# A change to a kernel

A Trainium2 kernel in raw Bass. Each change is traced through the code before it is run; then its result is given, and at the end why.

## The inputs

From the reference program:

~~~python
kernel_name = 'mk_gnn_ffn_d4_gnn_r32_64c004'
~~~

The reference program's inputs, by name, type and shape:

~~~text
x: float32 [3125, 256]
src: int32 [50000]
dst: int32 [50000]
edge_attr_4: float32 [50000, 4]
edge_attr_8: float32 [50000, 8]
L0_gnn_W: float32 [256, 256]
L0_gnn_a: float32 [512]
L0_ffn_router_w: float32 [32, 256]
L0_ffn_router_b: float32 [32]
L0_ffn_W1: float32 [32, 256, 64]
L0_ffn_b1: float32 [32, 64]
L0_ffn_W2: float32 [32, 64, 256]
L0_ffn_b2: float32 [32, 256]
L1_gnn_w1_s: float32 [64, 64]
L1_gnn_w1_v: float32 [64, 64]
L1_gnn_wsc_s: float32 [64, 64]
L1_gnn_wsc_v: float32 [64, 64]
L1_gnn_w2_s: float32 [128, 64]
L1_gnn_w2_v: float32 [128, 64]
L1_gnn_fc_w1: float32 [8, 64]
L1_gnn_fc_w2: float32 [64, 64]
L1_gnn_fc_w3: float32 [64, 256]
L1_gnn_g_s: float32 [64]
L1_gnn_g_v: float32 [64]
L1_ffn_router_w1: float32 [256, 128]
L1_ffn_router_b1: float32 [128]
L1_ffn_router_w2: float32 [128, 6]
L1_ffn_router_b2: float32 [6]
L1_ffn_expert_w1: float32 [6, 256, 256]
L1_ffn_expert_b1: float32 [6, 256]
L1_ffn_expert_w2: float32 [6, 256, 256]
L1_ffn_expert_b2: float32 [6, 256]
L1_ffn_expert_w3: float32 [6, 256, 256]
L1_ffn_expert_b3: float32 [6, 256]
L2_gnn_Wq: float32 [256, 256]
L2_gnn_bq: float32 [256]
L2_gnn_Wk: float32 [256, 256]
L2_gnn_bk: float32 [256]
L2_gnn_Wv: float32 [256, 256]
L2_gnn_bv: float32 [256]
L2_gnn_Wo: float32 [256, 256]
L2_gnn_bo: float32 [256]
L2_gnn_W1: float32 [256, 512]
L2_gnn_b1: float32 [512]
L2_gnn_W2: float32 [512, 256]
L2_gnn_b2: float32 [256]
L2_gnn_g1: float32 [256]
L2_gnn_be1: float32 [256]
L2_gnn_g2: float32 [256]
L2_gnn_be2: float32 [256]
L2_ffn_Wr: float32 [256, 8]
L2_ffn_br: float32 [8]
L2_ffn_W1: float32 [8, 256, 256]
L2_ffn_b1: float32 [8, 256]
L2_ffn_g1: float32 [8, 256]
L2_ffn_be1: float32 [8, 256]
L2_ffn_m1: float32 [8, 256]
L2_ffn_v1: float32 [8, 256]
L2_ffn_W2: float32 [8, 256, 256]
L2_ffn_b2: float32 [8, 256]
L2_ffn_g2: float32 [8, 256]
L2_ffn_be2: float32 [8, 256]
L2_ffn_m2: float32 [8, 256]
L2_ffn_v2: float32 [8, 256]
L2_ffn_Wo: float32 [8, 256, 256]
L2_ffn_bo: float32 [8, 256]
L3_gnn_W: float32 [4, 256, 64]
L3_gnn_att: float32 [4, 128]
L3_ffn_router_w: float32 [8, 256]
L3_ffn_w1: float32 [8, 256, 256]
L3_ffn_b1: float32 [8, 256]
L3_ffn_w2: float32 [8, 256, 256]
L3_ffn_b2: float32 [8, 256]
~~~

## The kernel

This version passes the check below. Parts that the changes do not touch are left out, as marked.

~~~python
from collections import namedtuple
from contextlib import ExitStack
import concourse.bass as bass
from concourse import mybir
FP = mybir.dt.float32
BF = mybir.dt.bfloat16
F16 = mybir.dt.float16
I32 = mybir.dt.int32
U32 = mybir.dt.uint32
ALU = mybir.AluOpType
ACT = mybir.ActivationFunctionType
AX = mybir.AxisListType
# ... lines 13 to 21 left out
G = 4
EP_ = 128 * EC
PIECE = 56
NSLOT = 58
NOBODY = -1.0e30
NG = NC // G
NH = NC // 2
SG = CS // G
TAIL = NN - (NT - 1) * 128
Stage = namedtuple("Stage", "pe dve act pool sp")
class Marks:
    def __init__(self, sem, base, n, step):
        self.sem, self.base, self.n, self.step = sem, base, n, step
    def at(self, i):
        return self.sem, self.base + (i + 1) * self.step
# ... lines 37 to 41 left out
        self.marks = marks
    def sem(self, i):
        return self.marks[i % len(self.marks)].sem
    def at(self, i):
        return self.marks[i % len(self.marks)].at(i // len(self.marks))
# ... lines 47 to 51 left out
        self.sem, self.n = sem, 0
    def up(self):
        self.n += 1
        return self.sem
    def now(self):
        return self.sem, self.n
def due(i, lag, n):
    return [i - lag] if 0 <= i - lag < n else []
def build(nc, A, out, stop=8):
    ctx = ExitStack()
    with ctx:
        def sb(name, shape, dt=FP):
            return ctx.enter_context(nc.sbuf_tensor(name, shape, dt))
        def dram(name, shape, dt=FP):
            return nc.dram_tensor(name, shape, dt).ap()
        counted = {}
        def marks(name, n, step=1):
# ... lines 69 to 75 left out
        P, V, S, Q = [Own(ctx.enter_context(nc.semaphore(f"own_{n}"))) for n in ("pe", "dve", "act", "pool")]
# ... lines 77 to 83 left out
        iotai = sb("iotai", [128, 128], I32)
# ... lines 85 to 93 left out
        TTR = sb("TTR", [1, 64], I32)
# ... lines 95 to 102 left out
        EARLY = 2 * PIECE * 12 + EC + 2 * CS
        bigt = sb("bigt", [128, BIG + EARLY])
        ATTR = bigt[:, BIG:BIG + 2 * PIECE * 12].rearrange("p (b c f) -> p b c f", b=2, f=12)
        APOS = bigt[:, BIG + 2 * PIECE * 12:BIG + EARLY - 2 * CS].bitcast(I32)
# ... lines 107 to 109 left out
        def region(shape, dt=FP):
# ... lines 111 to 117 left out
            if dt != FP:
# ... lines 119 to 121 left out
            elif len(shape) == 4:
                a = a.rearrange("p (a b c) -> p a b c", a=shape[1], b=shape[2])
            elif len(shape) == 5:
                a = a.rearrange("p (a b c d) -> p a b c d", a=shape[1], b=shape[2], c=shape[3])
            return a
        PB = [ctx.enter_context(nc.psum_tensor(f"PB{i}", [128, 512], FP)) for i in range(8)]
# ... lines 128 to 137 left out
        def tile_of(e, tag, table, i, keys=NT):
            if tag not in regs:
                regs[tag] = [e.alloc_register(f"{tag}_{j}") for j in range(2)]
# ... lines 141 to 143 left out
        def tiles_of(e, tag, table, i):
            if tag not in regs:
                regs[tag] = [[e.alloc_register(f"{tag}_{j}{h}") for h in range(2)] for j in range(2)]
# ... lines 147 to 155 left out
        def setup():
            icr = XNT[:, 0, 256:768].bitcast(I32).rearrange("p (b l) -> p b l", b=4)
            ici = XNT[:, 1, NP_ - NC:NP_].bitcast(I32)
            def pool(e):
                e.memset(ident[:, :], 0.0)
                e.memset(tri[:, :], 1.0)
                e.memset(padf[:, :], 1.0).then_inc(Q.up(), 1)
                e.wait_ge(*Q.now())
                e.affine_select(out=ident[:, :], in_=ident[:, :], compare_op=ALU.not_equal, fill=1.0,
                                base=0, pattern=[[-1, 128]], channel_multiplier=1)
                e.affine_select(out=tri[:, :], in_=tri[:, :], compare_op=ALU.is_gt, fill=0.0,
                                base=0, pattern=[[1, 128]], channel_multiplier=-1)
                e.affine_select(out=padf[:, :], in_=padf[:, :], compare_op=ALU.is_ge, fill=0.0,
                                base=-TAIL, pattern=[[0, 1]], channel_multiplier=1)
                e.iota(iotai[:, :], pattern=[[1, 128]], base=0, channel_multiplier=0)
                e.iota(icr, pattern=[[110, 4], [0, 128]], base=-220, channel_multiplier=1)
                e.iota(ici, pattern=[[1, NC]], base=0, channel_multiplier=0).then_inc(made.sem, 1)
                e.wait_ge(*consts.last)
            def dve(e):
# ... lines 175 to 181 left out
                e.tensor_copy(iota[:, :], iotai[:, :])
# ... lines 183 to 185 left out
                e.tensor_copy(iotab[:, :], iotai[:, :])
# ... lines 187 to 247 left out
                e.tensor_tensor(B, B, tot, ALU.add).then_inc(V.up(), 1)
                for c0, c1 in halves:
                    s, o = sc[:, :, c0:c1], oh[:, :, c0:c1]
                    e.wait_ge(*V.now())
                    e.tensor_tensor(s, s, B.unsqueeze(2).to_broadcast([128, E, c1 - c0]), ALU.add).then_inc(V.up(), 1)
                    e.wait_ge(*V.now())
                    e.tensor_tensor(s, s, o, ALU.mult).then_inc(V.up(), 1)
                    e.wait_ge(*V.now())
                    e.tensor_reduce(W[:, c0:c1], s.rearrange("p a b -> p b a"), axis=AX.X, op=ALU.add).then_inc(V.up(), 1)
                    e.wait_ge(*V.now())
                    e.tensor_copy(pos[:, c0:c1], W[:, c0:c1]).then_inc(placed.sem, 1)
                if then:
                    e.wait_ge(*placed.last)
                    then(e)
                e.memset(ta, 0.0).then_inc(V.up(), 1)
                for t in range(1, E):
                    e.wait_ge(*V.now())
                    e.scalar_tensor_tensor(out=ta, in0=iotan[:, 0:ntt], scalar=nch[:, t:t + 1], in1=ta,
                                           op0=ALU.is_ge, op1=ALU.add).then_inc(V.up(), 1)
                e.wait_ge(*V.now())
                e.tensor_copy(table[0:1, 0:ntt], ta[0:1, :]).then_inc(tiled.sem, 1)
            def pe(e):
                e.wait_ge(*key_counts.last)
                e.matmul(PB[0][:, 0:E], tri[:, :], cnt, start=True, stop=True)
                e.matmul(PB[1][:, 0:E], ones[:, :], cnt, start=True, stop=True).then_inc(key_totals.sem, 1)
            return pos, placed, tiled, ta, dve, pe
        PIECES = -(-EC // PIECE)
        recs_out = [marks(f"recs_out{h}", EC // PIECE // 2 + 1 - h * (PIECES % 2), 16 * PIECE) for h in range(2)]
        attr_first = marks("attr_first", 2, 16)
        attr_in = [marks(f"attr_in{h}", len(range(h, PIECES, 2)) - 1, 16) for h in range(2)]
        recs_next = [0, 0]
        def recs_at(piece):
            m = recs_out[piece % 2]
            return m.sem, m.base + 16 * sum(min(EC, q * PIECE + PIECE) - q * PIECE for q in range(piece % 2, piece + 1, 2))
        def rec_at(c):
            m, piece = recs_out[c // PIECE % 2], c // PIECE
            return m.sem, m.base + 16 * (sum(PIECE for q in range(piece % 2, piece, 2)) + c % PIECE + 1)
        def attr_load(e, piece, landed):
            c0, c1 = piece * PIECE, min(EC, piece * PIECE + PIECE)
            e.dma_start(ATTR[:, piece % 2, 0:c1 - c0, :], A["attr12"].rearrange(
                "(p c) f -> p c f", p=128)[:, c0:c1, :]).then_inc(landed.sem, 16)
        def attr_scatters(e, n):
            recs_next[1] = recs_next[0]
            for c in range(recs_next[0], min(EC, recs_next[0] + n)):
                piece, k = divmod(c, PIECE)
                if c == 0:
                    e.wait_ge(*attr_first.last)
                elif k == 0 and piece > 1:
                    e.wait_ge(*attr_in[piece % 2].at(piece // 2 - 1))
                if k == PIECE // 2 and 0 < piece < PIECES - 1:
# ... lines 298 to 304 stand in the diff
                recs_next[0] = c + 1
        bn = {}
        late = {}
        def tile_stats(e, t):
            if t == 0:
                late["layer"] = late.get("layer", -1) + 1
            head = late.get(("head", late["layer"]))
            e.bn_stats(out=stats[:, t, :], in_=X[:, t, :]).then_inc(V.up(), 1)
            bn[t] = V.now()
            if t:
                e.wait_ge(*bn[t - 1])
                m = e.bn_aggr(out=mv[:, t - 1, :], in_=stats[:, t - 1, :])
                if head and t % 5 == 0:
                    m.then_inc(head.norm.moments.sem, 1)
                else:
                    m.then_inc(V.up(), 1)
            if head and t >= head.LAG:
                head.dve_normal(e, t - head.LAG)
        class Norm:
            def __init__(self, parts=1):
                self.moments = marks("moments", parts)
                self.deviations = marks("deviations", parts)
                self.made = 0
            def dve_last(self, e):
                e.wait_ge(*bn[NT - 1])
                e.bn_aggr(out=mv[:, NT - 1, :], in_=stats[:, NT - 1, :]).then_inc(self.moments.sem, 1)
                self.dve_rstd(e)
# ... lines 332 to 415 left out
        class Sort:
            def __init__(self, K, O, bits, chunks, key, other, banks, picks, depth, batch, rows):
# ... lines 418 to 425 left out
                self.T, self.LO, self.HI, self.LW, self.W = [region([128, EC]) for _ in range(5)]
                self.N2 = region([128, EC, 2])
                self.ti, self.tj = [region([128, EC], I32) for _ in range(2)]
# ... lines 429 to 439 left out
                self.pi, self.pj = [region([128, chunks], I32) for _ in range(2)]
# ... lines 441 to 686 left out
        def l0_gnn():
            K, O = [region([128, EC], I32) for _ in range(2)]
# ... lines 689 to 692 left out
            base = cur[0]
# ... lines 694 to 760 left out
            def pool_sort(e):
                e.memset(UNIT, 0.0)
                e.memset(TRI2, 0.0).then_inc(Q.up(), 1)
                e.wait_ge(*Q.now())
# ... lines 765 to 768 left out
                e.memset(SEL, 0.0).then_inc(Q.up(), 1)
                e.wait_ge(*Q.now())
                e.affine_select(out=SEL, in_=SEL, compare_op=ALU.not_equal, fill=1.0, base=0,
                                pattern=[[1, NT], [0, 128]], channel_multiplier=-1).then_inc(Q.up(), 1)
                e.wait_ge(*Q.now())
                e.affine_select(out=SEL, in_=SEL, compare_op=ALU.not_equal, fill=1.0, base=32,
# ... lines 775 to 777 left out
                for c in range(190):
                    if c >= 16:
                        e.wait_ge(*sort_s.moved.at(2 * (c - 16)))
                    attr_scatters(e, 1)
# ... lines 782 to 835 left out
            cur[0] = base
            GB, OB, TB, EB = 8, 9, 3, 4
            ACC = region([128, NT, 259])
            Gt = region([128, GB, G, 258])
            OH = xflat[:, 0:OB * 512].rearrange("p (b g n) -> p b g n", b=OB, g=G)
            OHT = xflat[:, OB * 512:(OB + TB) * 512].rearrange("p (b n) -> p b n", b=TB)
            msg = region([128, 2, G, 259])
            lg = region([128, EB, G])
            lr = region([128, EB, G])
            ev = region([128, EB, G])
            rs = region([128, NT])
            MOVES, FIRST = 5, 26
            sort_d = Sort(O, K, 8, NC, DK[:, :], DO[:, :], (5, 6, (5, 6), (5, 6)), (SEL, UNIT, TRI2), 10, MOVES, False)
            gathered = ring("gathered", GB, SG, G)
            onehot = marks("onehot", SG)
            oh_turned = marks("oh_turned", SG)
            oht_kept = marks("oht_kept", SG)
            edge_key = marks("edge_key", SG)
            logit = marks("logit", SG)
            leaked = marks("logged", SG)
            weight = marks("weight", SG)
            weighed = marks("weighed", SG, 2)
            summed = marks("summed", SG, 2)
            added = marks("added", SG, 2)
            rowsums = marks("rowsums", 1)
            scaled = marks("scaled", NT)
            x_done = marks("x_done", NT)
            cleared = marks("cleared", 1)
            def half(m, hh):
                return m.sem, m.base + hh + 1
            def landed(g, n):
                m = gathered.marks[g % GB]
                return m.sem, m.base + 16 * (G * (g // GB) + n)
            def pool_edges(e):
                e.wait_ge(*sort_s.records.last)
                e.wait_ge(*zeroed.last)
                for end in tab_out.ends:
                    e.wait_ge(*end)
                for g in range(SG):
                    for j in range(G):
                        if g >= GB and j % 2 == 0:
                            e.wait_ge(*half(weighed, 2 * (g - GB) + j // 2))
# ... lines 878 to 886 stand in the diff
                        ).then_inc(gathered.sem(g), 16)
            def pe_dst(e, i):
                for t in range(NT):
                    if i == 1 + t // 4:
                        sort_d.pe_count(e, t)
                if i == 8:
                    sort_d.pe_blocks(e)
                if i == 9:
                    sort_d.pe_table(e)
                for t in range(NT):
                    if i == 11 + t // 2:
                        sort_d.pe_rank(e, t)
                for c in range(MOVES * (i - FIRST - 1), MOVES * (i - FIRST)):
                    if 0 <= c < EC:
                        sort_d.pe_move(e, c)
            def act_dst(e, i):
                for c in range(MOVES * (i - FIRST), MOVES * (i - FIRST + 1)):
                    if 0 <= c < EC:
                        sort_d.act_move(e, c)
            def dve_dst(e, i):
                if i == 0:
                    sort_d.dve_keys(e)
                for t in range(NT):
                    if i == t // 4:
                        sort_d.dve_tile(e, t)
                if i == 8:
                    sort_d.dve_blocks(e)
# ... lines 914 to 954 left out
            def act_edges(e):
                e.wait_ge(*cleared.last)
                for i in range(SG + 10):
                    for g in due(i, 8, SG):
                        e.wait_ge(*gathered.at(g))
# ... lines 960 to 962 left out
                        for j in range(G):
                            m = e.activation(msg[:, g % 2, j, 0:258], Gt[:, g % GB, j, :], ACT.Copy,
# ... lines 965 to 979 left out
            def dve_edges(e):
# ... lines 981 to 986 left out
                for i in range(SG + 10):
# ... lines 988 to 993 left out
                    for g in due(i, 5, SG):
                        e.wait_ge(*edge_key.at(g))
                        e.wait_ge(*gathered.at(g))
                        e.tensor_tensor(lg[:, g % EB, :], PB[2][:, 0:G], Gt[:, g % GB, :, 256],
# ... lines 998 to 1044 left out
        class LinearRouter:
# ... lines 1046 to 1062 left out
            def pe(self, e, turns):
                E = self.E
# ... lines 1065 to 1078 left out
            def dve(self, e, lgt):
                E = self.E
# ... lines 1081 to 1227 left out
        def routed(begun, E, K, NS, dims, W, B, columns, func, router, choose, keep=False, fine=None, last=False,
# ... lines 1229 to 1245 left out
            T = region([128, K * NT])
# ... lines 1247 to 1257 left out
            experts = marks("weights", sum(max(1, dims[l] // 128) + 1 for l in range(nl)), 16)
# ... lines 1259 to 1263 left out
            pos, placed, tiled, _, rank_dve, rank_pe = rank(T, K * NT, E, TTR, NS, 7)
# ... lines 1265 to 1272 left out
            rows_out = marks("x_away", 5, 16) if direct else marks("rows_out", NT, 16)
            kept = marks("kept", 1 if keep else 0)
            fetched = ring("gathered" if direct else "rec_in", NB, NS)
# ... lines 1276 to 1282 left out
            stored = ring("gathered" if direct else "rec_in", YB, NS, first=NB)
            returned = ring("rec_in", 5, 5, 2) if direct else ring("gathered", 4, NT)
            x_done = marks("x_done", NT, K)
            def x_at(n):
                return x_done.sem, x_done.base + n + 1
            def halves(l):
                return max(1, dims[l] // 128)
            def results_back(e, k):
                if keep:
                    e.wait_ge(*kept.last)
                e.wait_ge(*rows_out.last)
# ... lines 1294 to 1299 left out
            def sp(e):
# ... lines 1301 to 1306 left out
                for l in range(nl):
# ... lines 1308 to 1313 left out
                    elif folded:
# ... lines 1315 to 1318 left out
                if direct:
                    for h in range(5):
                        e.wait_ge(*turns.rows.at(5 * h + 4))
                        e.dma_start(YTAB[640 * h:640 * h + 640, :].rearrange("(t p) d -> p t d", p=128),
                                    xs[:, 5 * h:5 * h + 5, :]).then_inc(rows_out.sem, 16)
                    results_back(e, 0)
                else:
                    e.wait_ge(*rows_out.last)
# ... lines 1327 to 1480 left out
                            e.wait_ge(*x_at(n - 1))
                        if K == 1:
                            e.tensor_tensor(X[:, t, :], X[:, t, :], xs[:, n % 4, :], ALU.add).then_inc(x_done.sem, 1)
                        else:
                            e.scalar_tensor_tensor(out=X[:, t, :], in0=back[k][:, t, :], scalar=rw[:, k, t:t + 1],
                                                   in1=X[:, t, :], op0=ALU.mult, op1=ALU.add).then_inc(x_done.sem, 1)
                    if not last:
                        e.wait_ge(*x_done.at(t))
                        tile_stats(e, t)
            def pool(e):
                if direct:
                    e.wait_ge(*begun.last)
                    inverse.pool(e)
                    e.wait_ge(*inverse.found.last)
                    e.wait_ge(*rows_out.last)
                    for i in range(NS + 2 * top_l + 4):
                        for s in due(i, 2 * top_l + 4, NS):
                            e.wait_ge(*made.at(s))
                            e.indirect_dma_start(
                                out=OUTS, out_offset=bass.IndirectOffsetOnAxis(ap=inverse.to[:, s:s + 1].bitcast(U32), axis=0),
                                in_=yo[:, s % YB, :], in_offset=None).then_inc(stored.sem(s), 16)
                        for s in due(i, 0, NS):
                            if s >= NB:
                                e.wait_ge(*flipped.at(s - NB))
                            e.indirect_dma_start(
                                out=xin[:, s % NB, :], out_offset=None, in_=YTAB,
                                in_offset=bass.IndirectOffsetOnAxis(ap=inverse.source[:, s:s + 1].bitcast(U32), axis=0),
                            ).then_inc(fetched.sem(s), 16)
                    return
                attr_scatters(e, 78)
                e.wait_ge(*begun.last)
                e.wait_ge(*turns.rows.last)
# ... lines 1513 to 1519 stand in the diff
                        in_=xs[:, t, :], in_offset=None).then_inc(rows_out.sem, 16)
                attr_scatters(e, 78)
                e.wait_ge(*rows_out.last)
                for end in stored.ends:
                    e.wait_ge(*end)
                for t in range(NT):
                    if t >= 4:
                        e.wait_ge(*x_at(t - 4))
                    e.indirect_dma_start(
                        out=xs[:, t % 4, :], out_offset=None, in_=OUTS[0:NS * 128, :],
                        in_offset=bass.IndirectOffsetOnAxis(ap=pos[:, t:t + 1].bitcast(U32), axis=0),
                    ).then_inc(returned.sem(t), 16)
            return Stage(pe, dve, act, pool, sp), x_done
        class Inverse:
            STEP = 5
            def __init__(self, n, NS, pos, spare):
                self.n, self.NS, self.pos = n, NS, pos
                self.li = region([128, n], I32)
                self.ci = region([128, n], I32)
                self.lane = region([128, n], BF)
                self.chunk = region([128, n], BF)
                self.column = region([128, n], BF)
                self.lanes = region([128, n, 128], BF) if spare is None else spare.bitcast(BF).rearrange("p (c l) -> p c l", c=n)
                self.where = region([128, n, 2, NS], BF)
                self.own = region([128, 1])
                self.owni = region([128, 1], I32)
                self.both = region([128, 2 * NS])
                self.row = region([128, NS])
                self.none = region([128, NS])
                self.late = region([128, NS])
                self.spare = region([128, NS])
# ... lines 1551 to 1559 left out
            def pool(self, e):
                e.iota(self.owni, pattern=[[0, 1]], base=0, channel_multiplier=1).then_inc(self.numbered.sem, 1)
# ... lines 1562 to 1623 left out
        def l1_gnn(begun):
# ... lines 1625 to 1635 left out
            base = cur[0]
# ... lines 1637 to 1646 left out
            cur[0] = base
            GB, OB, RB = 5, 3, 12
            AT = region([128, RB, G, 12])
            Gt = region([128, GB, G, 256])
# ... lines 1651 to 1661 left out
            gathered = ring("gathered", GB, SG, G)
# ... lines 1663 to 1677 left out
            cur[0] = base
# ... lines 1679 to 1694 left out
            def half(m, n):
                return m.sem, m.base + n + 1
            def parts(ap):
                return ap[:, 0:64], ap[:, 64:256].rearrange("p (u d) -> p d u", d=3)
            def sp(e):
                e.wait_ge(*begun.last)
                e.wait_ge(*blanks.last)
                for W, ws, wv in ((Wy, "L1_gnn_w1_s", "L1_gnn_w1_v"), (Ws, "L1_gnn_wsc_s", "L1_gnn_wsc_v")):
                    for i in range(4):
                        h, k = i % 2, i // 2
                        e.dma_start(W[64 * h:64 * h + 64, k, 64 * h:64 * h + 64],
                                    A[ws if i == 0 else wv]).then_inc(weights.sem, 16)
                e.dma_start(w2s, A["L1_gnn_w2_s"]).then_inc(weights.sem, 16)
                e.dma_start(w2v, A["L1_gnn_w2_v"]).then_inc(weights.sem, 16)
                for h in range(2):
                    e.dma_start(f1[8 * h:8 * h + 8, 64 * h:64 * h + 64], A["L1_gnn_fc_w1"]).then_inc(weights.sem, 16)
                    e.dma_start(f2[64 * h:64 * h + 64, 64 * h:64 * h + 64], A["L1_gnn_fc_w2"]).then_inc(weights.sem, 16)
                    e.dma_start(f3[64 * h:64 * h + 64, :], A["L1_gnn_w3o"]).then_inc(weights.sem, 16)
                e.dma_start(gb, A["L1_gnn_g"][0, :].partition_broadcast(128)).then_inc(weights.sem, 16)
                for t in range(NT):
                    e.wait_ge(*y_kept.at(t))
                    e.dma_start(YTAB[t * 128:(t + 1) * 128, :], hb[:, t % 4, :]).then_inc(tab_out.sem(t), 16)
                for end in tab_out.ends:
                    e.wait_ge(*end)
                for h in range(2):
                    e.wait_ge(*recs_at(PIECES - 1 - h))
                for g in range(SG):
                    if g >= RB:
# ... lines 1723 to 1728 stand in the diff
                for end in tab_out.ends:
                    e.wait_ge(*end)
                for i in range(SG + 7):
                    for g in due(i, 2, SG):
                        e.wait_ge(*rec_in.at(g))
                        if g >= 2:
                            e.wait_ge(*at_turned.at(g - 2))
                        e.tensor_copy(cat[:, g % 2], AT[:, g % RB, :, 4:12].rearrange(
                            "p (h j) f -> p j h f", h=2)).then_inc(packed.sem, 1)
                    for g in due(i, 7, SG):
                        if g >= GB:
# ... lines 1740 to 1748 stand in the diff
                            ).then_inc(gathered.sem(g), 16)
            def pe(e):
                e.wait_ge(*begun.last)
                turns.pe(e)
                e.wait_ge(*wy.last)
                for t in range(NT):
                    e.wait_ge(*turns.xnt.at(t))
                    if t >= 2:
                        e.wait_ge(*y_kept.at(t - 2))
                    for k in range(2):
                        m = e.matmul(PB[2 + t % 2][:, k * 128:(k + 1) * 128], XNT[:, k, t * 128:(t + 1) * 128], Wy[:, k, :],
                                     start=True, stop=True)
                    m.then_inc(projected.sem, 1)
                e.wait_ge(*y_kept.last)
                for i in range(SG + 13):
                    for g in due(i, 12, SG):
                        e.wait_ge(*product.at(g))
                        e.wait_ge(*spread.at(g))
                        e.wait_ge(*onehot.at(g))
                        for h in range(2):
                            n = 2 * g + h
                            if n >= 3:
                                e.wait_ge(*half(added, n - 3))
                            for j in (2 * h, 2 * h + 1):
                                m = e.matmul(PB[5 + n % 3][:, :], OH[:, g % OB, j, :], M[:, g % 3, j, :],
                                             start=(j == 2 * h), stop=(j == 2 * h + 1))
                            m.then_inc(summed.sem, 1)
# ... lines 1776 to 1896 left out
            def dve(e):
# ... lines 1898 to 1919 left out
                for i in range(SG + 13):
# ... lines 1921 to 1929 left out
                    for g in due(i, 11, SG):
                        w, y, mm_, r, tb = Wt[:, g % 3], Gt[:, g % GB], M[:, g % 3], AT[:, g % RB], tB[:, g % 2]
# ... lines 1932 to 1936 left out
                        e.wait_ge(*gathered.at(g))
# ... lines 1938 to 1991 left out
        class Attention:
            H, R = 2, 8
            def __init__(self, ACC, OB, TB, lags, banks, own):
# ... lines 1995 to 2012 left out
                self.rest = region([128, C, 4])
# ... lines 2014 to 2069 left out
            def act_weighed(self, n):
                m = self.weighed3
                return m.sem, m.base + (2 - self.own) * (n // 2) + n // 2 + (n % 2 + 1 if self.own == 1 else 1)
# ... lines 2073 to 2106 left out
            def dve(self, e, logits, values, v_in):
                L, R, S = self.lags, self.R, self.S
                for i in range(NH + L.add + 1):
# ... lines 2110 to 2114 left out
                    for s in turn(i, L.split, R, S):
# ... lines 2116 to 2119 left out
                        e.tensor_tensor(self.rest[:, 0:n], self.BK[:, 0:4 * n].rearrange("p (c h) -> p c h", h=4),
# ... lines 2121 to 2133 left out
                    for s in turn(i, L.split, R, S):
                        n = self.columns(s)
                        e.wait_ge(*self.middle.at(s))
                        e.tensor_tensor(self.PC[:, s % 2, 0:n, 8:12], self.rest[:, 0:n], self.PC[:, s % 2, 0:n, 4:8],
                                        ALU.subtract).then_inc(self.low.sem, 1)
                    for s in turn(i, L.top, R, S):
                        n = self.columns(s)
                        e.wait_ge(*self.max_high.at(s))
                        e.tensor_tensor(self.rest[:, 0:n], self.nodes(self.MX[:, s % 2], s).rearrange("p h c -> p c h"),
                                        self.MXP[:, s % 2, 0:n, 0:4], ALU.subtract).then_inc(self.max_rested.sem, 1)
                    for g in turn(i, L.msg, 2, NG):
                        s = self.set_of(g)
                        e.wait_ge(*self.weight.at(s))
                        for landed in v_in(2 * g):
                            e.wait_ge(*landed)
# ... lines 2149 to 2156 left out
                    for s in turn(i, L.top, R, S):
                        n = self.columns(s)
                        e.wait_ge(*self.max_middle.at(s))
                        e.tensor_tensor(self.MXP[:, s % 2, 0:n, 8:12], self.rest[:, 0:n], self.MXP[:, s % 2, 0:n, 4:8],
# ... lines 2161 to 2262 left out
            def pe(self, e, edge_side):
                L, R, S, C = self.lags, self.R, self.S, self.C
# ... lines 2265 to 2308 left out
            def act(self, e, values, v_in):
                L, R, S = self.lags, self.R, self.S
                e.wait_ge(*self.prepared.last)
                for i in range(NH + L.add + 1):
# ... lines 2313 to 2327 left out
                    for n in turn(i, L.msg, 1, NH):
# ... lines 2329 to 2335 left out
                        for landed in v_in(n):
                            e.wait_ge(*landed)
# ... lines 2338 to 2345 left out
                    for s in turn(i, L.split, R, S):
                        n = self.columns(s)
                        e.wait_ge(*self.rested.at(s))
                        e.activation(self.PC[:, s % 2, 0:n, 4:8], self.rest[:, 0:n], ACT.Copy).then_inc(self.middle.sem, 1)
                    for s in turn(i, L.top, R, S):
                        n = self.columns(s)
                        e.wait_ge(*self.maxima.at(s))
                        if s >= 2:
                            e.wait_ge(*self.edge_max.at(s - 2))
                        e.activation(self.MXP[:, s % 2, 0:n, 0:4], self.nodes(self.MX[:, s % 2], s).rearrange("p h c -> p c h"),
                                     ACT.Copy).then_inc(self.max_high.sem, 1)
                        e.wait_ge(*self.drop.at(s))
                        if s >= 2:
                            e.wait_ge(*self.added.at(R * (s - 2)))
                        e.activation(self.fs[:, s % 2, :], self.fall, ACT.Exp).then_inc(self.shrink.sem, 1)
                        e.wait_ge(*self.max_rested.at(s))
                        e.activation(self.MXP[:, s % 2, 0:n, 4:8], self.rest[:, 0:n], ACT.Copy).then_inc(self.max_middle.sem, 1)
                    for s in turn(i, L.shift, R, S):
                        n = self.columns(s)
                        e.wait_ge(*self.shifted.at(s))
                        if s >= 2:
                            last = self.halves(s - 2)[-1] // 2
                            e.wait_ge(*self.weighed.at(last))
                            e.wait_ge(*self.weighed3.at(last))
                        e.activation(self.W[:, s % 2, 0:n], self.LOG[:, s % 2, 0:n], ACT.Exp).then_inc(self.weight.sem, 1)
        def gather_rows(e, dst, table, n, landed):
            g = n // 2
            for j in (n % 2 * 2, n % 2 * 2 + 1):
                e.indirect_dma_start(
                    out=dst[:, j, :], out_offset=None, in_=table,
                    in_offset=bass.IndirectOffsetOnAxis(ap=DO[:, g * G + j:g * G + j + 1].bitcast(U32), axis=0),
                ).then_inc(landed, 16)
        def l2_gnn(begun):
            room[0] = BIG + EARLY
            Q3 = region([128, 3, NT, D], BF)
            cols = region([128, 4, 2])
            mean = region([128, NT])
            dev = region([128, NT])
            drop = region([128, NT])
            ACC = region([128, NT, 260])
            after = cur[0]
            KVB, OWN = 9, 6
            SIDE, READ, SUM, AHEAD = 6, 8, 9, 5
            att = Attention(ACC, 12, 10, Lags(oh=1, turn=3, oht=4, side=SIDE, tl=16, scan=16, back=17, split=17, node=18, top=19,
                                              edge=20, shift=20, msg=21, total=23, add=24), (3, 7), 1)
            base = cur[0]
            rows = region([128, OWN, G, 516])
            more = X.rearrange("p t d -> p (t d)")[:, 0:3 * G * 516].rearrange("p (b g n) -> p b g n", b=3, g=G)
            pr_ = xflat[:, 3120:4144].rearrange("p (g n) -> p g n", g=G)
            QB = (1, 2, 6)
            cur[0] = base
            W = region([128, 2, 768])
            bq = region([128, 768])
            xn = region([128, 4, D])
            kv = region([128, 4, 516])
            qf = region([128, 4, D])
            qt = region([128, 4, D])
            sq = region([128, NT])
            cleared = marks("based", 1)
            weights = marks("weights", 7, 16)
            scaled = marks("scaled", 1)
            norm, norm_h = Norm(), Norm()
# ... lines 2408 to 2416 left out
            kv_in = ring("gathered", 2 * KVB, NH, 2)
# ... lines 2418 to 2422 left out
            first = (NG - KVB) % KVB
            held = NG - KVB + 1
            assert first + 1 < OWN
            cur[0] = base + first * G * 516
# ... lines 2427 to 2432 left out
            assert cur[0] <= base + (first + 2) * G * 516
            cur[0] = base + (first + 2) * G * 516
# ... lines 2435 to 2471 left out
                e.wait_ge(*att.weighed3.at(held))
                e.wait_ge(*qk.at(2 * held + 1))
                e.dma_start(Wo, halves_of(A["L2_gnn_Wo"])).then_inc(weights2.sem, 16)
                e.dma_start(bo, A["L2_gnn_bo"].partition_broadcast(128)).then_inc(weights2.sem, 16)
                e.dma_start(b2, A["L2_gnn_b2"].partition_broadcast(128)).then_inc(weights2.sem, 16)
                e.dma_start(b1c, A["L2_gnn_b1c"]).then_inc(weights2.sem, 16)
                e.dma_start(W1, halves_of(A["L2_gnn_W1"])).then_inc(weights2.sem, 16)
                e.dma_start(W2, halves_of(A["L2_gnn_W2"])).then_inc(weights2.sem, 16)
                e.wait_ge(*att.weighed.last)
                e.wait_ge(*att.weighed3.last)
                e.wait_ge(*x_away.last)
                for h in range(5):
                    e.dma_start(X[:, 5 * h:5 * h + 5, :],
                                XD[640 * h:640 * h + 640, :].rearrange("(t p) d -> p t d", p=128)).then_inc(x_back.sem, 16)
            def pool(e):
                e.wait_ge(*begun.last)
                e.memset(ACC, 0.0).then_inc(cleared.sem, 1)
                e.wait_ge(*q_kept.last)
                for end in tab_out.ends:
                    e.wait_ge(*end)
                e.wait_ge(*x_away.last)
                for n in range(NH):
                    g = n // 2
                    if g >= KVB:
                        if n % 2 == 0:
                            e.wait_ge(*att.weighed.at(g - KVB))
                        e.wait_ge(*att.act_weighed(n - 2 * KVB))
                        e.wait_ge(*qk.at(n - AHEAD))
# ... lines 2500 to 2506 stand in the diff
                    for g in due(i, 0, 7):
                        for t in GT[g]:
                            e.wait_ge(*normed.at(t))
                            e.tensor_tensor(HN[:, t, :], HN[:, t, :], bo, ALU.add).then_inc(based.sem, 1)
                            e.tensor_tensor(X[:, t, :], X[:, t, :], b2, ALU.add).then_inc(Q.up(), 1)
                        e.wait_ge(*Q.now())
                    for g in due(i, 1, 7):
                        for t in GT[g]:
                            e.wait_ge(*taken.at(t))
                            e.tensor_tensor(X[:, t, :], X[:, t, :], HN[:, t, :], ALU.add).then_inc(residual.sem, 1)
            def slot(g):
                b = g % KVB
                return rows[:, b] if b < OWN else more[:, b - OWN]
            def values(g):
                return slot(g)[:, :, 256:516]
            def edge_side(e, n, turned):
                tile = tile_of(e, "pe", TTD, n)
                if n >= len(QB):
                    e.wait_ge(*qk.at(n - len(QB)))
                for j, oht in enumerate(turned):
                    for k in range(3):
                        m = e.matmul(PB[QB[n % 3]][:, j * 256:(j + 1) * 256], oht,
                                     Q3[:, k, bass.ds(tile, 1), :].rearrange("p a n -> p (a n)"),
                                     start=(k == 0), stop=(k == 2))
                m.then_inc(edge_q.sem, 1)
            def pe(e):
                e.wait_ge(*begun.last)
# ... lines 2534 to 2586 left out
            def act(e):
# ... lines 2588 to 2603 left out
                att.act(e, values, lambda n: [kv_in.at(n)])
# ... lines 2605 to 2628 left out
            def logits(e, i):
                for n in turn(i, READ, 1, NH):
                    g, k = n // 2, n % 2
                    e.wait_ge(*edge_q.at(n))
                    e.wait_ge(*kv_in.at(n))
# ... lines 2634 to 2656 left out
            def dve(e):
# ... lines 2658 to 2710 left out
                att.dve(e, logits, values, lambda n: [kv_in.at(n)])
# ... lines 2712 to 2744 left out
        def l2_ffn(begun):
# ... lines 2746 to 2751 left out
            W = [region([128, 2, 2, D]) for _ in range(3)]
# ... lines 2753 to 2756 left out
            hT = [region([128, 2, 2, 512]) for _ in range(2)]
# ... lines 2758 to 2778 left out
            for q, (j, _, _) in enumerate(pairs):
# ... lines 2780 to 2783 left out
            x_done = Marks(added.sem, added.base + len(outs) - NT, NT, 1)
            def real_columns(g):
                return min(512, -(-(NN - 512 * g) // 8) * 8)
            def pair_taken(q):
                j, _, t1 = pairs[q]
# ... lines 2789 to 2802 left out
            def pe(e):
                e.wait_ge(*begun.last)
                e.wait_ge(*router_in.last)
                for i in range(NI + 2):
# ... lines 2807 to 2820 left out
                    for j in due(i, 2, NI):
                        x, g = IT[j]
                        e.wait_ge(*up_kept[1].at(j))
                        for q in of_job[j]:
                            if q >= 2:
                                e.wait_ge(*pair_taken(q - 2))
                            _, t0, t1 = pairs[q]
# ... lines 2828 to 2833 left out
                    for l, lag in ((1, 1), (0, 0)):
                        for j in due(i, lag, NI):
# ... lines 2836 to 2839 left out
                            elif g == 0:
                                e.wait_ge(*expert_in[x % 2].at(x // 2))
                            for c in range(2):
                                if j:
                                    e.wait_ge(up_kept[l].sem, up_kept[l].base + 2 * (j - 1) + c + 1)
# ... lines 2845 to 2849 left out
            def act(e):
# ... lines 2851 to 2855 left out
                for i in range(NI + 1):
# ... lines 2857 to 2864 left out
                    for l, lag in ((1, 1), (0, 0)):
                        for j in due(i, lag, NI):
# ... lines 2867 to 2873 left out
                            for c in range(2):
                                col = 2 * x + c
                                e.wait_ge(up[l].sem, up[l].base + 2 * j + c + 1)
# ... lines 2877 to 2879 left out
            def dve(e):
# ... lines 2881 to 2897 left out
                for i in range(NI + 2):
# ... lines 2899 to 2923 left out
                    for j in due(i, 2, NI):
                        x, g = IT[j]
                        for q in of_job[j]:
                            _, t0, t1 = pairs[q]
# ... lines 2928 to 2943 left out
        def l3_gnn(begun):
# ... lines 2945 to 2947 left out
            GB = 16
# ... lines 2949 to 2951 left out
            Gt = region([128, GB, G, 264])
# ... lines 2953 to 2957 left out
            v_in = ring("gathered", GB, NG, G)
# ... lines 2959 to 2970 left out
            cleared = marks("based", 1)
            weights = marks("weights", 3, 16)
            spread = marks("spread", 1)
            mixed = marks("mixed", 1)
            wx = marks("wx", 1)
            norm = Norm()
            turns = Turns(xn, 4)
            projected = marks("projected", NT)
            z_kept = marks("h_kept", NT)
            st_kept = marks("taken", NT)
            tab_out = ring("tab_out", 4, NT)
            keys_split = marks("degrees", 1)
            def sp(e):
                e.dma_start(Wx[:, :, 0:256], halves_of(A["L3_gnn_Wc"])).then_inc(weights.sem, 16)
                e.dma_start(WT, halves_of(A["L3_gnn_WT"])).then_inc(weights.sem, 16)
                e.dma_start(at, halves_of(A["L3_gnn_attT"])).then_inc(weights.sem, 16)
                for t in range(NT):
                    e.wait_ge(*z_kept.at(t))
                    e.wait_ge(*st_kept.at(t))
                    e.dma_start(ZTAB[t * 128:(t + 1) * 128, :], vb[:, t % 4, :]).then_inc(tab_out.sem(t), 16)
            def pool(e):
                e.wait_ge(*begun.last)
                e.memset(ACC, 0.0).then_inc(cleared.sem, 1)
                for end in tab_out.ends:
                    e.wait_ge(*end)
                for n in range(NH):
                    if n >= 2 * GB:
                        e.wait_ge(*att.added.at(n - 2 * GB))
                    elif n >= 8:
# ... lines 3000 to 3006 stand in the diff
            def edge_side(e, n, turned):
                s, c0 = n // att.R, n % att.R * att.H
                tile = tile_of(e, "pe", TTD, n)
                if c0 == 0 and s >= 2:
                    e.wait_ge(*edge_read.at(s - 2))
                for j, oht in enumerate(turned):
                    m = e.matmul(PB[1 + s % 2][:, 12 * (c0 + j):12 * (c0 + j) + 12], oht,
                                 ED3[:, bass.ds(tile, 1)].rearrange("p a k h -> p (a k h)"), start=True, stop=True)
                if n == att.halves(s)[-1]:
                    m.then_inc(edge_d.sem, 1)
            def pe_mixed(e):
                e.wait_ge(*weights.last)
                e.wait_ge(*spread.last)
                for k in range(2):
                    for o in range(2):
                        m = e.matmul(PB[5][:, 8 * k:8 * k + 8], WT[:, o, k * 128:(k + 1) * 128], AB[:, o, :],
                                     start=(o == 0), stop=(o == 1))
                m.then_inc(mixed.sem, 1)
            def dve_spread(e):
                e.memset(AB, 0.0).then_inc(V.up(), 1)
                e.wait_ge(*weights.last)
                e.wait_ge(*V.now())
                for h in range(4):
                    k, r = h // 2, 64 * (h % 2)
                    for c in range(2):
                        m = e.tensor_copy(AB[r:r + 64, k, 4 * c + h:4 * c + h + 1], at[r:r + 64, k, c:c + 1])
                m.then_inc(spread.sem, 1)
# ... lines 3034 to 3055 left out
            def act(e):
# ... lines 3057 to 3068 left out
                att.act(e, values, lambda n: [v_in.at(n // 2)])
            def logits(e, i):
                for s in turn(i, READ, att.R, att.S):
                    n, g0, g1 = att.columns(s), att.halves(s)[0] // 2, att.halves(s)[-1] // 2 + 1
                    b = g0 % GB
# ... lines 3074 to 3080 left out
                    for g in range(g0, g1):
                        e.wait_ge(*v_in.at(g))
# ... lines 3083 to 3092 left out
            def dve(e):
# ... lines 3094 to 3115 left out
                att.dve(e, logits, values, lambda n: [v_in.at(n // 2)])
# ... lines 3117 to 3136 left out
        def _(e):
# ... lines 3138 to 3140 left out
        def _(e):
# ... lines 3142 to 3144 left out
        def _(e):
# ... lines 3146 to 3148 left out
        def _(e):
# ... lines 3150 to 3152 left out
        def _(e):
# ... lines 3154 to 3162 left out
def kernel(**inputs):
# ... lines 3164 to 3199 left out
    out = nc.dram_tensor("out_0", (NN, D), FP, kind="ExternalOutput").ap()
# ... lines 3201 to 3203 left out
~~~

## The check

Each version is built for the chip and then run in the instruction-level simulator with its race detector on. The run must end, and the outputs must be finite and agree with the reference within bounds. A version can fail by a data race, a semaphore race, a deadlock, NaN or inf, wrong values, a read of memory that it has not written, or a refusal by the build. The simulator fills memory that was never written with NaN and refuses most reads of bytes that still belong to an earlier tile.

## Change 1, to the kernel above

~~~diff
--- before.py
+++ after.py
@@ -298,7 +298,7 @@
                     e.wait_ge(*recs_at(piece - 1))
                     attr_load(e, piece + 1, attr_in[(piece + 1) % 2])
                 if c > recs_next[1] + 1 and c % 2 == 0:
-                    e.wait_ge(*rec_at(c - 1))
+                    e.wait_ge(*rec_at(c - 2))
                 e.indirect_dma_start(
                     out=RECS, out_offset=bass.IndirectOffsetOnAxis(ap=APOS[:, c:c + 1].bitcast(U32), axis=0),
                     in_=ATTR[:, piece % 2, k, :], in_offset=None).then_inc(recs_out[piece % 2].sem, 16)
@@ -878,9 +878,9 @@
                         elif g >= 2 and j == 0:
                             e.wait_ge(*onehot.at(g - 2))
                         if j == 2:
-                            e.wait_ge(*landed(g, 2))
+                            e.wait_ge(*landed(g, 1))
                         elif g and j == 0:
-                            e.wait_ge(*gathered.at(g - 1))
+                            e.wait_ge(*landed(g - 1, 3))
                         e.indirect_dma_start(
                             out=Gt[:, g % GB, j, :], out_offset=None, in_=HTAB,
                             in_offset=bass.IndirectOffsetOnAxis(ap=SO[:, g * G + j:g * G + j + 1].bitcast(U32), axis=0),
@@ -1513,7 +1513,7 @@
                 e.wait_ge(*placed.last)
                 for t in range(NT):
                     if t and t % 2 == 0:
-                        e.wait_ge(*rows_out.at(t - 1))
+                        e.wait_ge(*rows_out.at(t - 2))
                     e.indirect_dma_start(
                         out=SRT[0:NS * 128, :],
                         out_offset=bass.IndirectOffsetOnAxis(ap=pos[:, t:t + 1].bitcast(U32), axis=0),
@@ -1723,6 +1723,9 @@
                         e.wait_ge(*summed.at(g - RB))
                     e.dma_start(AT[:, g % RB], RECS[g * G * 128:(g + 1) * G * 128, :].rearrange(
                         "(c p) f -> p c f", p=128)).then_inc(rec_in.sem(g), 16)
+            def landed(g, n):
+                m = gathered.marks[g % GB]
+                return m.sem, m.base + 16 * (G * (g // GB) + n)
             def pool(e):
                 attr_scatters(e, EC)
                 e.wait_ge(*y_kept.last)
@@ -1740,9 +1743,9 @@
                             e.wait_ge(*product.at(g - GB))
                         for j in range(G):
                             if j == 2:
-                                e.wait_ge(gathered.sem(g), gathered.marks[g % GB].base + 16 * (G * (g // GB) + 2))
+                                e.wait_ge(*landed(g, 1))
                             elif g and j == 0:
-                                e.wait_ge(*gathered.at(g - 1))
+                                e.wait_ge(*landed(g - 1, 3))
                             e.indirect_dma_start(
                                 out=Gt[:, g % GB, j, :], out_offset=None, in_=YTAB,
                                 in_offset=bass.IndirectOffsetOnAxis(ap=SO[:, g * G + j:g * G + j + 1].bitcast(U32), axis=0),
@@ -2500,7 +2503,8 @@
                     elif n >= 4:
                         e.wait_ge(*edge_q.at(n - 4))
                     if n:
-                        e.wait_ge(*kv_in.at(n - 1))
+                        m = kv_in.marks[(n - 1) % (2 * KVB)]
+                        e.wait_ge(m.sem, m.base + 32 * ((n - 1) // (2 * KVB)) + 16)
                     gather_rows(e, slot(g), KVTAB, n, kv_in.sem(n))
                 e.wait_ge(*weights2.last)
                 for i in range(8):
@@ -3000,7 +3004,7 @@
                         e.wait_ge(*att.onehot.at(n // 4 - 1))
                     if n:
                         m = v_in.marks[(n - 1) // 2 % GB]
-                        e.wait_ge(m.sem, m.base + 16 * (G * ((n - 1) // 2 // GB) + 2 * ((n - 1) % 2) + 2))
+                        e.wait_ge(m.sem, m.base + 16 * (G * ((n - 1) // 2 // GB) + 2 * ((n - 1) % 2) + 1))
                     gather_rows(e, Gt[:, n // 2 % GB], ZTAB, n, v_in.sem(n // 2))
             def values(g):
                 return Gt[:, g % GB, :, 0:260]
~~~

### Trace

1. The diff, hunk by hunk.
- `attr_scatters`: the throttle wait goes from `rec_at(c - 1)` to `rec_at(c - 2)`. It touches `recs_out[h]`, `RECS` and `ATTR`.
- `pool_edges`: at j == 2, `landed(g, 2)` becomes `landed(g, 1)`. At j == 0, `gathered.at(g - 1)` becomes `landed(g - 1, 3)`. It touches the `gathered` ring (GB = 8) and `Gt`.
- `routed` pool: `rows_out.at(t - 1)` becomes `rows_out.at(t - 2)`. It touches `SRT` and `xs`.
- `l1_gnn`: a helper `landed` is added and its two waits change as in `pool_edges` (GB = 5).
- `l2_gnn`: `kv_in.at(n - 1)` becomes half of that pair's count, base + 32·k + 16.
- `l3_gnn`: the last term goes from + 2 to + 1.

2. Names and arithmetic. The new `landed` in `l1_gnn` is defined before `pool` and closes over `gathered` and `GB`, both bound above it. In `l2_gnn`, `kv_in = ring("gathered", 2 * KVB, NH, 2)` has 18 marks and `KVB` = 9, so n = 1 indexes mark 0 and waits for base + 0 + 16. For n = 19 the index is 18 % 18 = 0 and the value is base + 32 + 16 = base + 48. In `l3_gnn`, n = 1 gives base + 16 and n = 2 gives base + 16·(2 + 1) = base + 48. Every value is reachable, because the DMAs that supply it are issued earlier on the same queue. No deadlock arises from these waits, since each target is lower than before and on the same semaphore.

3. Does any changed wait protect data? In `pool_edges`, reuse of slot g % 8 is held by `e.wait_ge(*half(weighed, 2 * (g - GB) + j // 2))`, which is kept. In `l1_gnn` the kept wait is `product.at(g - GB)`. In `l2_gnn` the kept waits are `att.weighed.at(g - KVB)`, `act_weighed` and `qk.at(n - AHEAD)`. In `l3_gnn` it is `att.added.at(n - 2 * GB)`. Readers use full counts: `e.wait_ge(*gathered.at(g))`, `kv_in.at(n)`, `v_in.at(g)`. The removed waits act as throttles, so data in `Gt` and `slot(g)` stays protected.

4. `ATTR` and `RECS`. Reloading a piece is guarded by `e.wait_ge(*recs_at(piece - 1))`, the whole count of the other parity's semaphore. The reader of `RECS` in `l1_gnn` waits for `recs_at(PIECES - 1 - h)` on both parities. The `SRT` scatters end with `e.wait_ge(*rows_out.last)` before `xs` is overwritten by the returning gathers. No memory race opens here.

5. What do the new values mean? Take `pool_edges`, g = 0. At j = 0 a gather is issued that increments `gathered.marks[0]` by 16. At j = 1 a second gather goes out on the same semaphore, with no wait between them. At j = 2 the code waits for `landed(0, 1)`, which is base + 16·(0 + 1) = base + 16. At that moment 32 increments are pending, 16 from each gather.

6. Is base + 16 met only by gather j = 0? These are indirect DMAs issued from GpSimd. The Trainium skill's DMA page says that each of up to 16 SDMA engines posts its own +1 when its share lands, and that when two DMAs in flight share one semaphore, an intermediate wait can pass before the earlier has fully landed, because the later one's early completions fill the count. Ten increments from j = 0 and six from j = 1 therefore satisfy base + 16. Queue order does not close it: the same page orders neither different engines nor completion of whole DMAs. The wait can be met by different increments.

7. Compare the earlier form. At j = 2 `landed(0, 2)` was base + 32, with exactly 32 increments issued, so only one set could meet it. At g = 1, j = 0, `gathered.at(0)` was base + 64 with 64 issued. Each throttle waited for everything issued on its semaphore. In the new form g = 1, j = 0 waits for `landed(0, 3)` = base + 48 while gathers j = 2 and j = 3 of group 0 may both be pending, up to 64. A middle trip is the same: g = 12 uses mark 4, and j = 2 waits for base + 16·(4·1 + 1) = base + 80 with 96 issued. The last group has the same shape.

8. Is there a later full wait that orders things anyway? Consumers' full waits come on other engines and do not precede the Pool wait at j = 2. For g = 0 nothing between the issue of j = 1 and the wait completes either gather. The wait stays ambiguous on its own terms, even though no bytes depend on it.

9. `attr_scatters`. In `pool_sort` it is called with n = 1, so `c > recs_next[1] + 1` is false and no changed wait is emitted. With `attr_scatters(e, 78)` the first even c that qualifies waits for `rec_at(c - 2)` while c - 1 is in flight. Where both are in the same piece they share `recs_out[piece % 2].sem`, so 16 of 32 pending increments can come from either. PIECE = 56 is even, so an even c with k = 0 names c - 2 and c - 1 of the previous piece, again one semaphore. Every such wait is ambiguous.

10. `rows_out` in `routed`: t = 2 waits for `rows_out.at(0)` = base + 16, while t = 0 and t = 1 have issued 32 on the same semaphore. `l1_gnn` g = 0, j = 2 repeats step 6. `gather_rows` issues two DMAs on one `landed` semaphore, so in `l2_gnn` n = 1 waits for 16 of 32, and in `l3_gnn` likewise.

11. Would the kept code contain such waits anyway? The printed lines split streams where a partial wait is needed: `recs_out` and `attr_in` have two semaphores by parity, and `tab_out`, `rec_in`, `gathered` and `returned` are rings. The printed partial waits that were traced name a whole issued count. The lines of `ring` are left out, but `at` and `sem` show one mark per slot.

12. Weighing. Values, shapes, space and slot reuse hold. The fault is the partial count with two DMAs in flight, present in all six places and independent of schedule, since no line orders the two gathers. The first met is expected in `pool_edges` at g = 0, j = 2, with base + 16. The forecast is a semaphore race; a pass remains possible only if the detector treats one Pool queue's completions as ordered.

Verdict before the run: it fails with a semaphore race (chance of passing: 22 in 100).

### Result

The version failed with a semaphore race.

~~~text
SemaphoreRace: Pool (I-84902) waits for semaphore $150 gathered0 >= 16, which can be met by Pool (I-84896) (incremented it to 16) and also by Pool (I-84899) (incremented it to 32): on hardware the wait may pass after either.
~~~

## Trying a fix

Step 6 found it: `gathered0 >= 16` is `landed(0, 1)`. I-84896 and I-84899 are likely gathers j = 0 and j = 1, reaching 16 and 32. Steps 7, 9 and 10 list the siblings. Each throttle needs the whole issued count on its semaphore.

~~~diff
--- before.py
+++ after.py
@@ -298,6 +298,6 @@
                     e.wait_ge(*recs_at(piece - 1))
                     attr_load(e, piece + 1, attr_in[(piece + 1) % 2])
-                if c > recs_next[1] + 1 and c % 2 == 0:
-                    e.wait_ge(*rec_at(c - 2))
+                if c > recs_next[1] + 1 and c % 4 == 0:
+                    e.wait_ge(*rec_at(c - 1))
                 e.indirect_dma_start(
                     out=RECS, out_offset=bass.IndirectOffsetOnAxis(ap=APOS[:, c:c + 1].bitcast(U32), axis=0),
@@ -878,8 +878,6 @@
                         elif g >= 2 and j == 0:
                             e.wait_ge(*onehot.at(g - 2))
-                        if j == 2:
-                            e.wait_ge(*landed(g, 1))
-                        elif g and j == 0:
-                            e.wait_ge(*landed(g - 1, 3))
+                        if g and j == 0:
+                            e.wait_ge(*gathered.at(g - 1))
                         e.indirect_dma_start(
                             out=Gt[:, g % GB, j, :], out_offset=None, in_=HTAB,
@@ -1513,6 +1511,6 @@
                 e.wait_ge(*placed.last)
                 for t in range(NT):
-                    if t and t % 2 == 0:
-                        e.wait_ge(*rows_out.at(t - 2))
+                    if t and t % 4 == 0:
+                        e.wait_ge(*rows_out.at(t - 1))
                     e.indirect_dma_start(
                         out=SRT[0:NS * 128, :],
@@ -1724,7 +1722,4 @@
                     e.dma_start(AT[:, g % RB], RECS[g * G * 128:(g + 1) * G * 128, :].rearrange(
                         "(c p) f -> p c f", p=128)).then_inc(rec_in.sem(g), 16)
-            def landed(g, n):
-                m = gathered.marks[g % GB]
-                return m.sem, m.base + 16 * (G * (g // GB) + n)
             def pool(e):
                 attr_scatters(e, EC)
@@ -1743,8 +1738,6 @@
                             e.wait_ge(*product.at(g - GB))
                         for j in range(G):
-                            if j == 2:
-                                e.wait_ge(*landed(g, 1))
-                            elif g and j == 0:
-                                e.wait_ge(*landed(g - 1, 3))
+                            if g and j == 0:
+                                e.wait_ge(*gathered.at(g - 1))
                             e.indirect_dma_start(
                                 out=Gt[:, g % GB, j, :], out_offset=None, in_=YTAB,
@@ -2503,7 +2496,6 @@
                     elif n >= 4:
                         e.wait_ge(*edge_q.at(n - 4))
-                    if n:
-                        m = kv_in.marks[(n - 1) % (2 * KVB)]
-                        e.wait_ge(m.sem, m.base + 32 * ((n - 1) // (2 * KVB)) + 16)
+                    if n >= 2:
+                        e.wait_ge(*kv_in.at(n - 2))
                     gather_rows(e, slot(g), KVTAB, n, kv_in.sem(n))
                 e.wait_ge(*weights2.last)
@@ -3003,7 +2995,6 @@
                     elif n >= 8:
                         e.wait_ge(*att.onehot.at(n // 4 - 1))
-                    if n:
-                        m = v_in.marks[(n - 1) // 2 % GB]
-                        e.wait_ge(m.sem, m.base + 16 * (G * ((n - 1) // 2 // GB) + 2 * ((n - 1) % 2) + 1))
+                    if n and n % 2 == 0:
+                        e.wait_ge(*v_in.at(n // 2 - 1))
                     gather_rows(e, Gt[:, n // 2 % GB], ZTAB, n, v_in.sem(n // 2))
             def values(g):
~~~

Every changed throttle now names all increments issued on its semaphore, and later ones follow the wait. Up to four DMAs may be pending between throttles, so the change's extra overlap survives. Slot guards and readers' full counts stay. `kv_in.at(n - 2)` uses another mark than n - 1. The remaining risks are a limit on pending Pool descriptors and a left-out reader that leaned on the older, tighter ordering; both look small. Chance of passing: 84 in 100.

The patched version passed the check.

The pass confirms the cure: no throttle takes a partial count any more. No hunk was tested alone, nor was the version run on a chip. "Up to four DMAs may be pending" is false for `attr_scatters`: `pool_sort`'s scatters follow one another without a `rec_at` wait. "Extra overlap survives" holds partly: `kv_in.at(n - 2)` keeps DMAs in flight across the throttle, those of n - 1 on another mark; elsewhere each throttle waits until everything issued on its semaphore has landed.

## Why change 1 failed

Among DMA increments, one that a wait does not count is safe only if it is ordered after the wait or after the counted increments; the second gather's are neither. The Trainium skill's DMA page gives the reason. Before the change each throttle named everything issued on its semaphore.

On a chip the wait may indeed pass after either gather, but no bytes rest on it: `half(weighed, ...)` guards slot reuse, and consumers wait for `gathered.at(g)`. For data only the checker objects.

The trace in hindsight. The forecast was right, and by the real cause. Steps 5 and 6 decided it, and they hold. Recounting agrees: g = 1, j = 0 waits for 48 of 64; g = 12, j = 2 for base + 80 of 96; `l2_gnn` n = 19 for base + 48. The result settles step 12's doubt whether one Pool queue's completions count as ordered: for two gathers in flight on one semaphore, they do not. Step 11 leaned on the left-out `ring` lines. The other five places of steps 9 and 10 were not reached by the message; the patched version has no partial throttle in any of them, so its pass does not show that each would have failed alone.

To carry over. When a throttle wait on a semaphore shared by several DMAs is lowered, count what has been issued on it by then: a target below that total is safe only where the increments it leaves out are ordered after those it counts. Otherwise any of the DMAs in flight can meet it, and the check refuses that even if no data depends on the wait.
